# A change to a kernel

A Trainium2 kernel in Tile for eight cores. Each change is traced through the code before it is run; then its result is given, and at the end why.

## The inputs

From the reference program:

~~~python
kernel_name = 'mk_seq_preln_d1_jaxref_r4_332231'
_drawn_inputs = setup_float32
def setup_float32(seed: int=0):
    np.random.seed(seed)
    _w = jnp.asarray
    def _L0_attn_setup():
        import jax, jax.numpy as jnp
        import numpy as np
        B, S, QD = (2, 1024, 512)
        H, D = (32, 64)
        INNER = H * D
        key = jax.random.key(0)
        ks = jax.random.split(key, 6)
        scale = 1.0 / np.sqrt(QD)
        return {'hidden_states': jax.random.normal(ks[0], (B, S, QD), dtype=jnp.float32), 'Wq': jax.random.normal(ks[1], (QD, INNER), dtype=jnp.float32) * scale, 'Wk': jax.random.normal(ks[2], (QD, INNER), dtype=jnp.float32) * scale, 'Wv': jax.random.normal(ks[3], (QD, INNER), dtype=jnp.float32) * scale, 'Wo': jax.random.normal(ks[4], (INNER, QD), dtype=jnp.float32) * (1.0 / np.sqrt(INNER)), 'bo': jax.random.normal(ks[5], (QD,), dtype=jnp.float32) * 0.01}
    _L0_attn_in = _L0_attn_setup()
    def _L0_ffn_setup():
        import jax, jax.numpy as jnp
        import numpy as np
        E, TOP_K, D, H = (8, 2, 512, 352)
        B, S = (2, 512)
        key = jax.random.key(0)
        ks = jax.random.split(key, 8)
        x = jax.random.normal(ks[0], (B, S, D), dtype=jnp.float32)
        gate_w = jax.random.normal(ks[1], (E, D), dtype=jnp.float32) * (1.0 / np.sqrt(D))
        gate_b = jax.random.normal(ks[2], (E,), dtype=jnp.float32) * 0.01
        bias = jnp.zeros((E,), dtype=jnp.float32)
        w1 = jax.random.normal(ks[3], (E, H, D), dtype=jnp.float32) * (1.0 / np.sqrt(D))
        b1 = jax.random.normal(ks[4], (E, H), dtype=jnp.float32) * 0.01
        w2 = jax.random.normal(ks[5], (E, D, H), dtype=jnp.float32) * (1.0 / np.sqrt(H))
        b2 = jax.random.normal(ks[6], (E, D), dtype=jnp.float32) * 0.01
        return {'x': x, 'gate_w': gate_w, 'gate_b': gate_b, 'bias': bias, 'w1': w1, 'b1': b1, 'w2': w2, 'b2': b2}
    _L0_ffn_in = _L0_ffn_setup()
    _d = {'L0_attn_hidden_states': _L0_attn_in['hidden_states'], 'L0_attn_Wq': _L0_attn_in['Wq'], 'L0_attn_Wk': _L0_attn_in['Wk'], 'L0_attn_Wv': _L0_attn_in['Wv'], 'L0_attn_Wo': _L0_attn_in['Wo'], 'L0_attn_bo': _L0_attn_in['bo'], 'L0_ffn_gate_w': _L0_ffn_in['gate_w'], 'L0_ffn_gate_b': _L0_ffn_in['gate_b'], 'L0_ffn_bias': _L0_ffn_in['bias'], 'L0_ffn_w1': _L0_ffn_in['w1'], 'L0_ffn_b1': _L0_ffn_in['b1'], 'L0_ffn_w2': _L0_ffn_in['w2'], 'L0_ffn_b2': _L0_ffn_in['b2']}
    _x0 = _d['L0_attn_hidden_states']
    _d['L0_attn_hidden_states'] = jax.random.normal(jax.random.fold_in(jax.random.key(0), 1), (1, 2048, 512), dtype=_x0.dtype)
    del _x0
    return _d
def setup_float32(seed=0):
    import zlib
    import numpy as np
    out = dict(_drawn_inputs(seed))
    spreads = {'L0_ffn_bias': (0.0, 0.1)}
    factors = {'L0_ffn_b1': 8.0, 'L0_ffn_b2': 8.0}
    for name, (base, spread) in spreads.items():
        noise = np.random.default_rng([zlib.crc32(name.encode()), seed]).standard_normal(out[name].shape)
        drawn = base * np.exp(spread * noise) if base else spread * noise
        out[name] = jnp.asarray(drawn.astype(out[name].dtype))
    for name, factor in factors.items():
        out[name] = (out[name] * factor).astype(out[name].dtype)
    return out
def setup_inputs():
    return {k: jnp.asarray(v).astype(jnp.bfloat16) for k, v in setup_float32(0).items()}
~~~

## The kernel

This version passes the check below.

~~~python
from contextlib import ExitStack
from concourse import bass, mybir
from concourse.kernels.custom_comms.operand import get_peer_info
from concourse.libnrt import PhysicalAddress, logical_to_physical_core_id
F32 = mybir.dt.float32
BF16 = mybir.dt.bfloat16
U32 = mybir.dt.uint32
ALU = mybir.AluOpType
ACT = mybir.ActivationFunctionType
ENG = mybir.EngineType
CORES = ("core_a", "core_b", "hbm")
G = 2816
NT = 22
def first_of_chip(arm):
    rank = arm.logical % 8
    node = arm.node_id_4
    dst = PhysicalAddress.from_phys(logical_to_physical_core_id(arm.logical - rank, node), node)
    peer = get_peer_info(arm.pa, dst)
    mask, bits = 0, [b for b in range(16) if peer.peer_dma_mask >> b & 1][-8:]
    for b in bits:
        mask |= 1 << b
    assert len(bits) == 8
    return rank, dict(pid=peer.peer_pid, routing_id=peer.peer_routing_id, dma_engine_mask=mask)
def input_shard_spec():
    return {
        "L0_attn_hidden_states": (None, CORES, None),
        "L0_ffn_w1": (None, None, CORES),
        "L0_ffn_w2": (None, CORES, None),
    }
def kernel(tc, ins, outs):
    nc = tc.nc
    x_d = ins["L0_attn_hidden_states"]
    out_d = outs[0]
    def after(later, earlier, why):
        tc.add_manual_dep(later.ins, earlier.ins.name,
                          mybir.DependencyInfo(mybir.DependencyClass.Sync, mybir.DependencyReason.DATA), reason=why)
    def behind(later, earlier):
        tc.add_manual_dep(later.ins, earlier.ins.name,
                          mybir.DependencyInfo(mybir.DependencyClass.NoSync, mybir.DependencyReason.DATA),
                          reason="engine order")
    with ExitStack() as ctx:
        const = ctx.enter_context(tc.tile_pool(name="const", bufs=1))
        big = ctx.enter_context(tc.tile_pool(name="big", bufs=1))
        work = ctx.enter_context(tc.tile_pool(name="work", bufs=2))
        PS = bass.MemoryType.PSUM
        mm = ctx.enter_context(tc.tile_pool(name="mm", bufs=2, space=PS))
        nmp = ctx.enter_context(tc.tile_pool(name="nmp", bufs=2, space=PS))
        tpp = ctx.enter_context(tc.tile_pool(name="tpp", bufs=2, space=PS))
        dram = ctx.enter_context(tc.tile_pool(name="dram", bufs=1, space=bass.MemoryType.DRAM))
        ph1 = tc.alloc_tile_pool(name="ph1", bufs=1)
        kvr = [big.tile([128, 8, 65], BF16, name=f"kvr{g}") for g in range(2)]
        kvg = [big.tile([128, 8, 65], BF16, name=f"kvg{g}") for g in range(2)]
        w1a = big.tile([128, 4, G], BF16, name="w1a")
        w2a = big.tile([128, 8, NT, 64], BF16, name="w2a")
        OUT = ((0, 0, 512), (1, 0, 256), (1, 256, 256))
        og = [big.tile([128, 8, n], BF16, name=f"og{i}") for i, (_, _, n) in enumerate(OUT)]
        nc.scalar.preload_act_table_set("silu_and_others")
        warm = const.tile([128, 512], BF16, name="warm")
        warmed = nc.vector.memset(warm[:], 0.0)
        xs = [const.tile([128, 512], BF16, name=f"xs{t}") for t in range(2)]
        for t in range(2):
            nc.sync.dma_start(out=xs[t][:], in_=x_d[0, t * 128:(t + 1) * 128, :])
        w = {}
        def load_w2(e0, e1):
            for a in range(2):
                nc.sync.dma_start(out=w2s[64 * a:64 * a + 64, e0:e1, :],
                                  in_=ins["L0_ffn_w2"][4 * a + e0:4 * a + e1].rearrange("e d h -> d e h"))
        def load_w(nm, key, c, pool):
            tl = pool.tile([128, 4, 512], BF16, name=f"{nm}{c}")
            w[nm, c] = tl
            if c == 0 and pool is ph1:
                for k in (0, 2):
                    nc.sync.dma_start(
                        out=tl[:, k:k + 2, :],
                        in_=ins[key][k * 128:k * 128 + 256, 0:512].rearrange("(k p) n -> p k n", p=128))
                    if k == 0 and nm == "wk":
                        load_w2(0, 2)
                return None
            return nc.sync.dma_start(
                out=tl[:], in_=ins[key][:, c * 512:(c + 1) * 512].rearrange("(k p) n -> p k n", p=128))
        w1s = big.tile([128, 11, 2, 64], BF16, name="w1s")
        w2s = big.tile([128, 4, 352], BF16, name="w2s")
        load_w("wk", "L0_attn_Wk", 0, ph1)
        load_w("wv", "L0_attn_Wv", 0, ph1)
        last = None
        gw = const.tile([8, 512], BF16, name="gw")
        b1r = const.tile([128, 128], BF16, name="b1r")
        behind(nc.vector.memset(b1r[:], 0.0), warmed)
        bob = const.tile([128, 512], BF16, name="bob")
        gb2 = const.tile([128, 2, 8], BF16, name="gb2")
        for c in range(1, 4):
            load_w("wk", "L0_attn_Wk", c, ph1)
            if c == 1:
                load_w2(2, 4)
            if c == 2:
                for a in range(2):
                    nc.sync.dma_start(
                        out=w1s[:, :, a, :],
                        in_=ins["L0_ffn_w1"][4 * a:4 * a + 4].rearrange("e h d -> (e h) d").rearrange(
                            "(j p) d -> p j d", p=128))
            load_w("wv", "L0_attn_Wv", c, ph1)
            if c == 3:
                nc.sync.dma_start(out=gw[:], in_=ins["L0_ffn_gate_w"][:, :])
                nc.sync.dma_start(out=b1r[0:NT, :], in_=ins["L0_ffn_b1"][:, :].flatten().rearrange("(t p) -> t p", p=128))
                nc.sync.dma_start(out=bob[:], in_=ins["L0_attn_bo"][None, :].to_broadcast([128, 512]))
                nc.sync.dma_start(out=gb2[:, 0, :], in_=ins["L0_ffn_gate_b"][None, :].to_broadcast([128, 8]))
                nc.sync.dma_start(out=gb2[:, 1, :], in_=ins["L0_ffn_bias"][None, :].to_broadcast([128, 8]))
        for c in range(4):
            last = load_w("wq", "L0_attn_Wq", c, big)
        ident = const.tile([128, 128], BF16, name="ident")
        nc.gpsimd.memset(ident[:], 1.0)
        nc.gpsimd.affine_select(out=ident[:], in_=ident[:], pattern=[[1, 128]], base=0, channel_multiplier=-1,
                                compare_op=ALU.is_equal, fill=0.0)
        neghalf = const.tile([128, 1], F32, name="neghalf")
        nc.gpsimd.memset(neghalf[:], -0.5)
        half = const.tile([128, 1], F32, name="half")
        nc.gpsimd.memset(half[:], 0.5)
        def ln_stats(src):
            st = work.tile([128, 6], F32, name="st")
            mv = work.tile([128, 2], F32, name="mv")
            rs = work.tile([128, 2], F32, name="rs")
            nc.vector.bn_stats(out=st[:], in_=src)
            nc.vector.bn_aggr(out=mv[:], in_=st[:])
            nc.vector.tensor_scalar_add(rs[:, 1:2], mv[:, 1:2], 1e-5)
            nc.gpsimd.tensor_tensor(rs[:, 0:1], rs[:, 1:2], neghalf[:], ALU.pow)
            xc = work.tile([128, 4, 8, 16], F32, name="xc")
            nc.vector.tensor_scalar_sub(xc[:], src.rearrange("p (r k q) -> p k r q", r=8, k=4), mv[:, 0:1])
            return mv, rs, xc
        xnT = big.tile([128, 4, 256], BF16, name="xnT")
        xn = []
        rs1 = [const.tile([128, 1], F32, name=f"rs1{t}") for t in range(2)]
        clamp = [const.tile([128, 1], F32, name=f"clamp{t}") for t in range(2)]
        for t in range(2):
            junk = work.tile([128, 512], BF16, name="junk")
            mean = work.tile([128, 1], F32, name="mean")
            first = nc.vector.tensor_scalar(out=junk[:], in0=xs[t][:], scalar1=1.0 / 512, scalar2=None, op0=ALU.mult,
                                            op1=ALU.add, accum_out=mean[:])
            if t == 1:
                behind(first, centered)
            xn.append(work.tile([128, 512], BF16, name="xn"))
            centered = nc.vector.tensor_scalar_sub(xn[t][:], xs[t][:], mean[:, 0:1])
        vs, pows = [], []
        for t in range(2):
            st = work.tile([128, 6], F32, name="st")
            mv = work.tile([128, 2], F32, name="mv")
            behind(nc.vector.bn_stats(out=st[:], in_=xs[t][:]), centered)
            nc.vector.bn_aggr(out=mv[:], in_=st[:])
            vs.append(work.tile([128, 1], F32, name="v"))
            centered = nc.vector.tensor_scalar_add(vs[t][:], mv[:, 1:2], 1e-5)
            pows.append(nc.gpsimd.tensor_tensor(rs1[t][:], vs[t][:], neghalf[:], ALU.pow))
        for t in range(2):
            behind(nc.gpsimd.tensor_tensor(clamp[t][:], vs[t][:], half[:], ALU.pow), pows[1])
            nc.gpsimd.tensor_scalar_mul(clamp[t][:], clamp[t][:], 1e-6)
        K = [ph1.tile([128, 2048], BF16, name=f"K{t}") for t in range(2)]
        V = [ph1.tile([128, 16, 130], BF16, name=f"V{t}") for t in range(2)]
        for t in range(2):
            nc.gpsimd.memset(V[t][:].rearrange("p a (h e) -> p (a h) e", h=2)[:, :, 64:65], 1.0)
        sched = tc.manual_schedule(engines={ENG.PE})
        ctx.enter_context(sched)
        cc = ctx.enter_context(tc.collective(
            replica_groups=[list(range(8))],
            shared_outs=[kvr[0][:], kvr[1][:], kvg[0][:], kvg[1][:], w1a[:], w2a[:], *[o[:] for o in og]], sems=8))
        s_x0, s_x1, s_g1, s_w1, s_w2, *s_o = cc.sems
        ps = mm.tile([128, 512], F32, name="ps")
        for i in range(6):
            nc.tensor.matmul(ps[:], lhsT=warm[:, 0:128], rhs=warm[:], start=True, stop=True)
        def x_tr(t):
            tp = tpp.tile([128, 4, 128], BF16, name="tp")
            for k in range(4):
                nc.tensor.transpose(tp[:, k, :], xn[t][:, k * 128:(k + 1) * 128], ident[:])
            tok = slice(t * 128, t * 128 + 128)
            nc.scalar.copy(out=xnT[:, 0:2, tok], in_=tp[:, 0:2, :])
            return nc.scalar.copy(out=xnT[:, 2:4, tok], in_=tp[:, 2:4, :])
        pay = [big.tile([128, 8, 65], BF16, name=f"pay{g}") for g in range(2)]
        kvo = [big.tile([128, 65], BF16, name=f"kvo{g}") for g in range(2)]
        w2t = big.tile([128, NT, 64], BF16, name="w2t")
        w2sf = w2s[:].rearrange("p e h -> p (e h)")
        def proj_k(c):
            for t in range(2):
                if c < 2:
                    ps = nmp.tile([128, 512], F32, name="nm")
                else:
                    ps = mm.tile([128, 512], F32, name="ps")
                for k in range(4):
                    nc.tensor.matmul(ps[:], lhsT=xnT[:, k, t * 128:(t + 1) * 128], rhs=w["wk", c][:, k, :],
                                     start=k == 0, stop=k == 3)
                e = nc.scalar.activation(out=K[t][:, c * 512:(c + 1) * 512], in_=ps[:], func=ACT.Relu,
                                     scale=rs1[t][:, 0:1])
            return e
        def proj_v(c, gather=None):
            for t in range(2):
                ps = mm.tile([128, 512], F32, name="ps")
                for k in range(4):
                    nc.tensor.matmul(ps[:], lhsT=xnT[:, k, t * 128:(t + 1) * 128], rhs=w["wv", c][:, k, :],
                                     start=k == 0, stop=k == 3)
                e = nc.vector.tensor_scalar_mul(
                    V[t][:].rearrange("p a (h e) -> p (a h) e", h=2)[:, 8 * c:8 * c + 8, 0:64],
                    ps[:].rearrange("p (a e) -> p a e", a=8), rs1[t][:, 0:1])
                if gather is not None and t == 0:
                    n, _, red = gather(0)
                    behind(red, e)
                elif gather is not None:
                    behind(e, red)
            return gather and n
        def kvpairs(g):
            ps = nmp.tile([128, 2, 512], F32, name="nm")
            for c in range(2):
                for i in range(4):
                    p = 8 * g + 4 * c + i
                    for t in range(2):
                        for h in range(2):
                            nc.tensor.matmul(ps[64 * h:64 * h + 64, c, 65 * i:65 * i + 65],
                                             lhsT=K[t][:, p * 128 + 64 * h:p * 128 + 64 * h + 64],
                                             rhs=V[t][:, p, 65 * h:65 * h + 65], start=t == 0, stop=t == 1,
                                             tile_position=(0, 64 * h))
            nc.vector.tensor_copy(out=pay[g][:].rearrange("p (c a) e -> p c (a e)", c=2), in_=ps[:, :, 0:260])
        def kv_share(g):
            n = cc.remote_dma_broadcast_einops(kvr[g][:], pay[g][:], remote_sem=(s_x0, s_x1)[g],
                                               rearrange="R P S F -> S P R F")
            trig = cc.last_trigger
            if g:
                cc.wait_inc(s_x1, n_g0 + n, acquire=[kvg[0][:], kvr[1][:]])
            else:
                cc.wait_inc(s_x0, n, acquire=[kvr[0][:]])
            return trig
        def kv_gather(g):
            with nc.allow_low_precision("summed in fp32, then rounded to the matmul's bf16"):
                red = nc.vector.reduce_sum(out=kvo[g][:], in_=kvr[g][:].rearrange("p r c -> p c r"),
                                           axis=mybir.AxisListType.X)
            n = cc.remote_dma_broadcast_einops(kvg[g][:], kvo[g][:], remote_sem=(s_x1, s_g1)[g],
                                               repeat="R p c -> S p R c")
            last = cc.last_trigger
            if g:
                cc.wait_inc(s_g1, n, acquire=[kvg[1][:]])
            return n, last, red
        w1t = big.tile([128, 11, 128], BF16, name="w1t")
        HALVES = ((0, 6), (6, 11))
        W2_HALVES = ((0, 5), (5, 11))
        def w2_tr(b):
            lo, hi = W2_HALVES[b]
            if b:
                tp = tpp.tile([128, 6, 128], BF16, name="tp")
            else:
                tp = mm.tile([128, 6, 128], BF16, name="ps")
            for j in range(lo, hi):
                nc.tensor.transpose(tp[:, j - lo, :], w2sf[:, j * 128:(j + 1) * 128], ident[:])
            return tp
        def w2_copy(b, tp):
            lo, hi = W2_HALVES[b]
            return nc.scalar.copy(out=w2t[:].rearrange("p (a j) d -> p j a d", a=2)[:, lo:hi, :, :],
                           in_=tp[:, 0:hi - lo, :].rearrange("p j (a d) -> p j a d", a=2))
        def w1_tr(b):
            lo, hi = HALVES[b]
            tp = tpp.tile([128, 6, 128], BF16, name="tp")
            for j in range(lo, hi):
                nc.tensor.transpose(tp[:, j - lo, :], w1s[:, j, :, :].rearrange("p a d -> p (a d)"), ident[:])
            nc.vector.tensor_copy(out=w1t[:, lo:hi, :], in_=tp[:, 0:hi - lo, :])
        x_tr(0)
        last_x = x_tr(1)
        behind(w2_copy(0, w2_tr(0)), last_x)
        proj_k(0)
        proj_v(0)
        proj_k(1)
        proj_v(1)
        proj_k(2)
        kvpairs(0)
        share0 = kv_share(0)
        proj_v(2)
        proj_k(3)
        n_g0 = proj_v(3, kv_gather)
        n1 = 0
        def send_w1(kk, dep=None):
            a, k = divmod(kk, 4)
            n = cc.remote_dma_broadcast_einops(
                w1a[:, k, a * 1408:a * 1408 + 1408],
                w1t[16 * kk:16 * kk + 16, :, :].rearrange("p j c -> p (j c)"), remote_sem=s_w1,
                repeat="R p c -> S (R p) c")
            if dep is not None:
                after(cc.last_trigger, dep, "behind the loads")
            return n
        iota8 = const.tile([128, 8], F32, name="iota8")
        nc.gpsimd.iota(iota8[:], pattern=[[1, 8]], base=0, channel_multiplier=0, allow_small_or_imprecise_dtypes=True)
        xb = [const.tile([128, 512], F32, name=f"xb{t}") for t in range(2)]
        for t in range(2):
            behind(nc.gpsimd.tensor_add(xb[t][:], xs[t][:], bob[:]), share0)
        gb = const.tile([128, 8], F32, name="gb")
        nc.gpsimd.tensor_add(gb[:], gb2[:, 0, :], gb2[:, 1, :])
        gwp = const.tile([128, 4, 8, 16], BF16, name="gwp")
        nc.gpsimd.memset(gwp[:], 0.0)
        behind(nc.gpsimd.tensor_copy(out=gwp[0:8], in_=gw[:].rearrange("e (r k q) -> e k r q", r=8, k=4)), share0)
        cT = [const.tile([128, 128], BF16, name=f"cT{t}") for t in range(2)]
        cbl = [const.tile([128, 128], BF16, name=f"cbl{t}") for t in range(2)]
        for t in range(2):
            nc.gpsimd.memset(cbl[t][:], 0.0)
        gwT = const.tile([128, 4, 8], BF16, name="gwT")
        b1T = const.tile([128, NT], F32, name="b1T")
        def small_tr():
            tp = tpp.tile([128, 4 * 8 + NT], F32, name="tp")
            for k in range(4):
                nc.tensor.matmul(tp[:, 8 * k:8 * k + 8], lhsT=gwp[:, k, :, :].rearrange("e r q -> e (r q)"),
                                 rhs=ident[:, 0:8], start=True, stop=True)
            nc.tensor.matmul(tp[:, 32:32 + NT], lhsT=b1r[:], rhs=ident[:, 0:NT], start=True, stop=True)
            nc.vector.tensor_copy(out=gwT[:].rearrange("p a b -> p (a b)"), in_=tp[:, 0:32])
            nc.vector.tensor_copy(out=b1T[:], in_=tp[:, 32:32 + NT])
        qT = big.tile([128, 16, 256], BF16, name="qT")
        def qproj(j, between=lambda: None):
            ps = mm.tile([128, 2, 256], F32, name="ps")
            for i in range(2):
                if i:
                    between()
                p = 2 * j + i
                for k in range(4):
                    nc.tensor.matmul(ps[:, i, :], lhsT=w["wq", p // 4][:, k, (p % 4) * 128:(p % 4 + 1) * 128],
                                     rhs=xnT[:, k, :], start=k == 0, stop=k == 3)
            nc.scalar.activation(out=qT[:, 2 * j:2 * j + 2, :], in_=ps[:], func=ACT.Relu)
        qproj(0)
        kvpairs(1)
        ph1.release()
        ph2 = ctx.enter_context(tc.tile_pool(name="ph2", bufs=1, reuse_waits="tile"))
        wo = []
        for c in range(4):
            wo.append(big.tile([128, 4, 512], BF16, name=f"wo{c}"))
        def load_wo(c, dep=None):
            d = nc.sync.dma_start(
                out=wo[c][:],
                in_=ins["L0_attn_Wo"][c * 512:(c + 1) * 512, :].rearrange("(k p) n -> p k n", p=128))
            if dep is not None:
                after(d, dep, "behind the exchange")
            return d
        load_wo(0, kv_share(1))
        w1_tr(0)
        qproj(1)
        w1_tr(1)
        qproj(2)
        small_tr()
        n1 = send_w1(0)
        _, x2t, red = kv_gather(1)
        for c in range(1, 4):
            d = load_wo(c, x2t)
        for kk in range(1, 3):
            n1 += send_w1(kk)
        for kk in range(3, 8):
            n1 += send_w1(kk, d)
        cc.wait_inc(s_w1, n1, acquire=[w1a[:]])
        qproj(3)
        aT = [ph2.tile([128, 16, 128], BF16, name=f"aT{t}") for t in range(2)]
        aN = [ph2.tile([128, 16, 2, 64], BF16, name=f"aN{t}") for t in range(2)]
        def attn(*slots, first=None):
            ps = nmp.tile([128, 2, 512], F32, name="nm")
            i = 0
            for t, p0, n in slots:
                for p in range(p0, p0 + n):
                    for h in range(2):
                        nc.tensor.matmul(ps[:, h, 65 * i:65 * i + 65],
                                         lhsT=qT[64 * h:64 * h + 64, p, t * 128:(t + 1) * 128],
                                         rhs=kvg[p // 8][64 * h:64 * h + 64, p % 8, :], start=True, stop=True,
                                         tile_position=(64 * h, 0))
                    i += 1
            rc = work.tile([128, 2, 7], F32, name="rc")
            pv = ps[:, :, 0:65 * i].rearrange("p h (a e) -> p h a e", e=65)
            a = 0
            for t, p0, n in slots:
                e = nc.vector.tensor_scalar_max(rc[:, :, a:a + n], pv[:, :, a:a + n, 64], clamp[t][:, 0:1])
                a += n
            if first is not None:
                behind(e, first)
            nc.vector.reciprocal(rc[:, :, 0:i], rc[:, :, 0:i])
            a = 0
            for t, p0, n in slots:
                nc.vector.tensor_mul(aN[t][:, p0:p0 + n, :, :].rearrange("p a h e -> p h a e"),
                                     pv[:, :, a:a + n, 0:64],
                                     rc[:, :, a:a + n].unsqueeze(3).to_broadcast([128, 2, n, 64]))
                a += n
        def attn_tr(t, b):
            tp = tpp.tile([128, 8, 128], BF16, name="tp")
            for i in range(8):
                nc.tensor.transpose(tp[:, i, :], aN[t][:, b * 8 + i, :, :].rearrange("p h e -> p (h e)"), ident[:])
            for i, j in ((0, 2), (2, 4), (4, 8)):
                nc.scalar.copy(out=aT[t][:, b * 8 + i:b * 8 + j, :], in_=tp[:, i:j, :])
        x2 = [ph2.tile([128, 512], F32, name=f"x2{t}") for t in range(2)]
        xT = ph2.tile([128, 4, 2, 128], BF16, name="xT")
        xTl = ph2.tile([128, 4, 2, 128], BF16, name="xTl")
        cb = [ph2.tile([128, 8, 128], BF16, name=f"cb{t}") for t in range(2)]
        hs = ph2.tile([128, NT, 2, 128], BF16, name="hs")
        hw = ph2.tile([128, NT, 2, 128], BF16, name="hw")
        acc = {}
        def wo_mm(t, lo, hi):
            if lo == 0:
                acc[t] = mm.tile([128, 512], F32, name="ps")
            for p in range(lo, hi):
                nc.tensor.matmul(acc[t][:], lhsT=aT[t][:, p, :], rhs=wo[p // 4][:, p % 4, :],
                                 start=p == 0, stop=p == 15)
        hilo = {}
        gate = {}
        b2g = [[ph2.tile([128, 512], BF16, name=f"b2g{t}{j}") for j in range(2)] for t in range(2)]
        def ln2(t):
            nc.vector.tensor_add(x2[t][:], acc[t][:], xb[t][:])
            mv, rs, xc = ln_stats(x2[t][:])
            hi = work.tile([128, 4, 8, 16], BF16, name="hi")
            lo = work.tile([128, 4, 8, 16], BF16, name="lo")
            nc.vector.tensor_scalar_mul(hi[:], xc[:], rs[:, 0:1])
            nc.vector.scalar_tensor_tensor(out=lo[:], in0=xc[:], scalar=rs[:, 0:1], in1=hi[:], op0=ALU.mult,
                                           op1=ALU.subtract)
            hilo[t] = hi, lo
        def ln2_tr(t, which):
            src, dst = hilo[t][which], (xT, xTl)[which]
            tp = tpp.tile([128, 4, 128], BF16, name="tp")
            for k in range(4):
                nc.tensor.transpose(tp[:, k, :], src[:, k, :, :].rearrange("p r q -> p (r q)"), ident[:])
            if t == 0 and which == 0:
                nc.scalar.copy(out=dst[:, :, t, :], in_=tp[:])
            else:
                nc.vector.tensor_copy(out=dst[:, :, t, :], in_=tp[:])
        def score(t):
            sps = tpp.tile([128, 8], F32, name="tp")
            n = 0
            for src in (xT, xTl):
                for k in range(4):
                    nc.tensor.matmul(sps[:], lhsT=src[:, k, t, :], rhs=gwT[:, k, :], start=n == 0, stop=n == 7)
                    n += 1
            sc = work.tile([128, 8], F32, name="sc")
            nc.vector.tensor_add(sc[:], sps[:], gb[:])
            m8 = work.tile([128, 8], F32, name="m8")
            ix = work.tile([128, 8], U32, name="ix")
            ixf = work.tile([128, 2], F32, name="ixf")
            nc.vector.max(out=m8[:], in_=sc[:])
            df = work.tile([128, 1], F32, name="df")
            nc.vector.tensor_sub(df[:], m8[:, 0:1], m8[:, 1:2])
            nc.vector.max_index(out=ix[:], in_max=m8[:], in_values=sc[:])
            for j in range(2):
                nc.gpsimd.indirect_dma_start(b2g[t][j][:], None, ins["L0_ffn_b2"][:, :],
                                             bass.IndirectOffsetOnAxis(ap=ix[:, j:j + 1], axis=0))
            nc.vector.tensor_copy(out=ixf[:], in_=ix[:, 0:2])
            th = work.tile([128, 1], F32, name="th")
            nc.scalar.activation(out=th[:], in_=df[:], func=ACT.Tanh, scale=0.5)
            pp = work.tile([128, 2], F32, name="pp")
            nc.vector.tensor_scalar(out=pp[:, 0:1], in0=th[:], scalar1=0.5, scalar2=0.5, op0=ALU.mult, op1=ALU.add)
            nc.vector.tensor_scalar(out=pp[:, 1:2], in0=th[:], scalar1=-0.5, scalar2=0.5, op0=ALU.mult, op1=ALU.add)
            c1 = work.tile([128, 8], F32, name="c1")
            c2 = work.tile([128, 8], F32, name="c2")
            nc.vector.tensor_scalar(out=c1[:], in0=iota8[:], scalar1=ixf[:, 0:1], scalar2=pp[:, 0:1],
                                    op0=ALU.is_equal, op1=ALU.mult)
            nc.vector.tensor_scalar(out=c2[:], in0=iota8[:], scalar1=ixf[:, 1:2], scalar2=pp[:, 1:2],
                                    op0=ALU.is_equal, op1=ALU.mult)
            gate[t] = pp, nc.vector.tensor_add(cbl[t][:, 0:8], c1[:], c2[:])
        def add_b2(t, earlier):
            for j in range(2):
                behind(nc.vector.scalar_tensor_tensor(out=x2[t][:], in0=b2g[t][j][:], scalar=gate[t][0][:, j:j + 1],
                                                      in1=x2[t][:], op0=ALU.mult, op1=ALU.add), earlier)
        def comb_t(t):
            tp = tpp.tile([128, 128], BF16, name="tp")
            nc.tensor.transpose(tp[:], cbl[t][:], ident[:])
            nc.vector.tensor_copy(out=cT[t][:], in_=tp[:])
            cd = dram.tile([8, 128], BF16, name=f"cd{t}")
            nc.sync.dma_start(out=cd[:], in_=cT[t][0:8, :])
            nc.sync.dma_start(out=cb[t][:].rearrange("p e c -> p (e c)"),
                              in_=cd[:].rearrange("e c -> (e c)")[None, :].to_broadcast([128, 1024]))
        def s1(t, b):
            lo, hi = 4 * b, min(NT, 4 * b + 4)
            if b % 3 == 2:
                ps = nmp.tile([128, 4, 128], F32, name="nm")
            else:
                ps = mm.tile([128, 4, 128], F32, name="ps")
            for tt in range(lo, hi):
                for k in range(4):
                    nc.tensor.matmul(ps[:, tt - lo, :], lhsT=w1a[:, k, tt * 128:(tt + 1) * 128], rhs=xT[:, k, t, :],
                                     start=k == 0, stop=k == 3)
            for tt in range(lo, hi):
                nc.scalar.activation(out=hs[:, tt, t, :], in_=ps[:, tt - lo, :], func=ACT.Silu,
                                     bias=b1T[:, tt:tt + 1])
        def weigh(t):
            for tt in range(NT):
                e0, e1 = (tt * 128) // 352, (tt * 128 + 127) // 352
                last = nc.vector.tensor_mul(hw[:, tt, t, :], hs[:, tt, t, :], cb[t][:, e1, :])
                if e0 != e1:
                    a = e1 * 352 - tt * 128
                    last = nc.vector.tensor_mul(hw[0:a, tt, t, :], hs[0:a, tt, t, :], cb[t][0:a, e0, :])
            return last
        def s2(t, r0, r1):
            n = r1 - r0
            ps = nmp.tile([128, 2, 512], F32, name="nm")
            o = ps[:, 0, 0:64 * n]
            for tt in range(NT):
                nc.tensor.matmul(o.rearrange("p (r d) -> p r d", r=n), lhsT=hw[:, tt, t, :],
                                 rhs=w2a[:, r0:r1, tt, :], start=tt == 0, stop=tt == NT - 1)
            i = t + (t and r0 // 4)
            out = og[i][:, 0, 64 * r0 - OUT[i][1]:64 * r1 - OUT[i][1]]
            nc.vector.tensor_add(out, o, x2[t][:, 64 * r0:64 * r1])
        def emit(*pieces):
            for arm in tc.SwitchCoreId([ENG.Pool, ENG.SP], n=256):
                rank, route = first_of_chip(arm)
                for i, c0, c1 in pieces:
                    t, o0, n = OUT[i]
                    if rank:
                        cc.remote_dma(og[i][:, rank, c0:c1], og[i][:, 0, c0:c1], remote_sem=s_o[i], **route)
                    elif c1 == n:
                        cc.wait_inc(s_o[i], 56 * sum(p[0] == i for p in pieces), acquire=[og[i][:]])
                        nc.sync.dma_start(
                            out=out_d[0, :, o0:o0 + n].rearrange("(r t p) d -> t p r d", r=8, t=2)[t], in_=og[i][:])
        attn((0, 0, 6), first=red)
        attn((1, 0, 6))
        qproj(4)
        qproj(5)
        qproj(6, lambda: (attn((0, 6, 4)), attn((1, 6, 4))))
        qproj(7)
        attn_tr(0, 0)
        w2_copy(1, w2_tr(1))
        attn((0, 10, 6))
        attn((1, 10, 6))
        wo_mm(0, 0, 4)
        attn_tr(1, 0)
        n2 = cc.remote_dma_broadcast_einops(
            w2a[:].rearrange("p r a b -> p r (a b)"), w2t[:].rearrange("p a b -> p (a b)"), remote_sem=s_w2,
            repeat="R p c -> S p R c")
        cc.wait_inc(s_w2, n2, acquire=[w2a[:]])
        wo_mm(0, 4, 7)
        attn_tr(0, 1)
        attn_tr(1, 1)
        wo_mm(0, 7, 16)
        ln2(0)
        wo_mm(1, 0, 13)
        ln2_tr(0, 0)
        wo_mm(1, 13, 15)
        ln2_tr(0, 1)
        wo_mm(1, 15, 16)
        s1(0, 0)
        score(0)
        ln2(1)
        s1(0, 1)
        s1(0, 2)
        s1(0, 3)
        ln2_tr(1, 0)
        s1(0, 4)
        ln2_tr(1, 1)
        comb_t(0)
        s1(0, 5)
        score(1)
        s1(1, 0)
        s1(1, 1)
        s1(1, 2)
        comb_t(1)
        add_b2(0, gate[1][1])
        weigh(0)
        s1(1, 3)
        s1(1, 4)
        s1(1, 5)
        s2(0, 0, 4)
        s2(0, 4, 8)
        add_b2(1, weigh(1))
        s2(1, 0, 4)
        s2(1, 4, 7)
        s2(1, 7, 8)
        emit((0, 0, 256), (0, 256, 512), (1, 0, 256), (2, 0, 192), (2, 192, 256))
~~~

## The check

Each version is built for the chip and then run in the instruction-level simulator with its race detector on. The run must end, and the outputs must be finite and agree with the reference within bounds. A version can fail by a data race, a semaphore race, a deadlock, NaN or inf, wrong values, a read of memory that it has not written, or a refusal by the build. The simulator fills memory that was never written with NaN and refuses most reads of bytes that still belong to an earlier tile. Tile gives a tile its slot at its first write; tiles of one tag take their slots in the order in which the code first writes them, while other ready work may be reordered; a deadlock over slots is found when the kernel is built. The race detector takes semaphore waits and drains, with what follows from them, as order. Queue order serves between TensorE's matmuls and transposes, except in the row-tile case below; on another engine it does not order a compute instruction's write after an earlier compute instruction's read, whatever the distance. It also counts as data races, when nothing orders them, two engines on one PSUM bank and 32-partition quadrant, reads included; two matmuls from different row tiles of one tiling mode into one bank and quadrant; and two Pool instructions in which different Q7 cores both read or both write the same 16 partitions, the cores being counted from each operand's start partition. A wait on an engine's compute instruction covers its earlier compute instructions. Most reads of SBUF or PSUM bytes last written under another tensor's name are refused, padding included.

## Change 1, to the kernel above

~~~diff
--- before.py
+++ after.py
@@ -49,7 +49,8 @@
         dram = ctx.enter_context(tc.tile_pool(name="dram", bufs=1, space=bass.MemoryType.DRAM))
         ph1 = tc.alloc_tile_pool(name="ph1", bufs=1)
         kvr = [big.tile([128, 8, 65], BF16, name=f"kvr{g}") for g in range(2)]
-        kvg = [big.tile([128, 8, 65], BF16, name=f"kvg{g}") for g in range(2)]
+        zg = [big.tile([128, 8, 2], BF16, name=f"zg{g}") for g in range(2)]
+        mg = [big.tile([128, 8, 512], BF16, name=f"mg{g}") for g in range(2)]
         w1a = big.tile([128, 4, G], BF16, name="w1a")
         w2a = big.tile([128, 8, NT, 64], BF16, name="w2a")
         OUT = ((0, 0, 512), (1, 0, 256), (1, 256, 256))
@@ -82,7 +83,6 @@
         w2s = big.tile([128, 4, 352], BF16, name="w2s")
         load_w("wk", "L0_attn_Wk", 0, ph1)
         load_w("wv", "L0_attn_Wv", 0, ph1)
-        last = None
         gw = const.tile([8, 512], BF16, name="gw")
         b1r = const.tile([128, 128], BF16, name="b1r")
         behind(nc.vector.memset(b1r[:], 0.0), warmed)
@@ -105,8 +105,12 @@
                 nc.sync.dma_start(out=bob[:], in_=ins["L0_attn_bo"][None, :].to_broadcast([128, 512]))
                 nc.sync.dma_start(out=gb2[:, 0, :], in_=ins["L0_ffn_gate_b"][None, :].to_broadcast([128, 8]))
                 nc.sync.dma_start(out=gb2[:, 1, :], in_=ins["L0_ffn_bias"][None, :].to_broadcast([128, 8]))
+        wom = big.tile([128, 2, 512], BF16, name="wom")
+        pid = nc.sync.partition_id()
+        for g in range(2):
+            nc.sync.dma_start(out=wom[:, g, :], in_=ins["L0_attn_Wo"][bass.ds(pid * 128 + 1024 * g, 128), :])
         for c in range(4):
-            last = load_w("wq", "L0_attn_Wq", c, big)
+            load_w("wq", "L0_attn_Wq", c, big)
         ident = const.tile([128, 128], BF16, name="ident")
         nc.gpsimd.memset(ident[:], 1.0)
         nc.gpsimd.affine_select(out=ident[:], in_=ident[:], pattern=[[1, 128]], base=0, channel_multiplier=-1,
@@ -115,6 +119,20 @@
         nc.gpsimd.memset(neghalf[:], -0.5)
         half = const.tile([128, 1], F32, name="half")
         nc.gpsimd.memset(half[:], 0.5)
+        hmask = const.tile([128, 2], BF16, name="hmask")
+        nc.gpsimd.memset(hmask[:], 0.0)
+        nc.gpsimd.memset(hmask[0:64, 0:1], 1.0)
+        nc.gpsimd.memset(hmask[64:128, 1:2], 1.0)
+        sel = const.tile([128, 8, 128], BF16, name="sel")
+        nc.gpsimd.memset(sel[:], 1.0)
+        s64 = sel[:].rearrange("r p c -> r (p c)")
+        nc.gpsimd.affine_select(out=s64, in_=s64, pattern=[[1, 1024]], base=0, channel_multiplier=-64,
+                                compare_op=ALU.is_ge, fill=0.0)
+        nc.gpsimd.affine_select(out=s64, in_=s64, pattern=[[-1, 1024]], base=63, channel_multiplier=64,
+                                compare_op=ALU.is_ge, fill=0.0)
+        rb = [const.tile([128, 2, 128], BF16, name=f"rb{g}") for g in range(2)]
+        for g in range(2):
+            nc.gpsimd.memset(rb[g][:], 0.0)
         def ln_stats(src):
             st = work.tile([128, 6], F32, name="st")
             mv = work.tile([128, 2], F32, name="mv")
@@ -159,8 +177,8 @@
         ctx.enter_context(sched)
         cc = ctx.enter_context(tc.collective(
             replica_groups=[list(range(8))],
-            shared_outs=[kvr[0][:], kvr[1][:], kvg[0][:], kvg[1][:], w1a[:], w2a[:], *[o[:] for o in og]], sems=8))
-        s_x0, s_x1, s_g1, s_w1, s_w2, *s_o = cc.sems
+            shared_outs=[kvr[0][:], kvr[1][:], zg[0][:], zg[1][:], mg[0][:], mg[1][:], w1a[:], w2a[:], *[o[:] for o in og]], sems=9))
+        s_x0, s_x1, s_g1, s_m1, s_w1, s_w2, *s_o = cc.sems
         ps = mm.tile([128, 512], F32, name="ps")
         for i in range(6):
             nc.tensor.matmul(ps[:], lhsT=warm[:, 0:128], rhs=warm[:], start=True, stop=True)
@@ -219,20 +237,40 @@
                                                rearrange="R P S F -> S P R F")
             trig = cc.last_trigger
             if g:
-                cc.wait_inc(s_x1, n_g0 + n, acquire=[kvg[0][:], kvr[1][:]])
+                cc.wait_inc(s_x1, n_g0 + n, acquire=[zg[0][:], kvr[1][:]])
             else:
                 cc.wait_inc(s_x0, n, acquire=[kvr[0][:]])
             return trig
+        zb = [big.tile([128, 2], BF16, name=f"zb{g}") for g in range(2)]
+        kvd = [big.tile([128, 2, 64], BF16, name=f"kvd{g}") for g in range(2)]
+        kvt = [big.tile([128, 128], BF16, name=f"kvt{g}") for g in range(2)]
+        mo = [big.tile([128, 512], BF16, name=f"mo{g}") for g in range(2)]
         def kv_gather(g):
             with nc.allow_low_precision("summed in fp32, then rounded to the matmul's bf16"):
                 red = nc.vector.reduce_sum(out=kvo[g][:], in_=kvr[g][:].rearrange("p r c -> p c r"),
                                            axis=mybir.AxisListType.X)
-            n = cc.remote_dma_broadcast_einops(kvg[g][:], kvo[g][:], remote_sem=(s_x1, s_g1)[g],
+            z = nc.vector.tensor_mul(zb[g][:], kvo[g][:, 64:65].to_broadcast([128, 2]), hmask[:])
+            n = cc.remote_dma_broadcast_einops(zg[g][:], zb[g][:], remote_sem=(s_x1, s_g1)[g],
                                                repeat="R p c -> S p R c")
             last = cc.last_trigger
+            d = nc.vector.tensor_mul(kvd[g][:], kvo[g][:, 0:64].unsqueeze(1).to_broadcast([128, 2, 64]),
+                                     hmask[:].unsqueeze(2).to_broadcast([128, 2, 64]))
             if g:
-                cc.wait_inc(s_g1, n, acquire=[kvg[1][:]])
-            return n, last, red
+                cc.wait_inc(s_g1, n_m0 + n, acquire=[mg[0][:], zg[1][:]])
+            return n, last, d
+        def kv_tr(g):
+            tp = tpp.tile([128, 128], BF16, name="tp")
+            nc.tensor.transpose(tp[:], kvd[g][:].rearrange("p h e -> p (h e)"), ident[:])
+            nc.vector.tensor_copy(out=kvt[g][:], in_=tp[:])
+        def kv_wo(g):
+            ps = mm.tile([128, 512], F32, name="ps")
+            nc.tensor.matmul(ps[:], lhsT=kvt[g][:], rhs=wom[:, g, :], start=True, stop=True)
+            nc.scalar.copy(out=mo[g][:], in_=ps[:])
+            n = cc.remote_dma_broadcast_einops(mg[g][:], mo[g][:], remote_sem=(s_g1, s_m1)[g],
+                                               repeat="R p c -> S p R c")
+            if g:
+                cc.wait_inc(s_m1, n, acquire=[mg[1][:]])
+            return n
         w1t = big.tile([128, 11, 128], BF16, name="w1t")
         HALVES = ((0, 6), (6, 11))
         W2_HALVES = ((0, 5), (5, 11))
@@ -317,66 +355,44 @@
         kvpairs(1)
         ph1.release()
         ph2 = ctx.enter_context(tc.tile_pool(name="ph2", bufs=1, reuse_waits="tile"))
-        wo = []
-        for c in range(4):
-            wo.append(big.tile([128, 4, 512], BF16, name=f"wo{c}"))
-        def load_wo(c, dep=None):
-            d = nc.sync.dma_start(
-                out=wo[c][:],
-                in_=ins["L0_attn_Wo"][c * 512:(c + 1) * 512, :].rearrange("(k p) n -> p k n", p=128))
-            if dep is not None:
-                after(d, dep, "behind the exchange")
-            return d
-        load_wo(0, kv_share(1))
+        kv_share(1)
         w1_tr(0)
+        kv_tr(0)
         qproj(1)
+        n_m0 = kv_wo(0)
         w1_tr(1)
         qproj(2)
         small_tr()
-        n1 = send_w1(0)
-        _, x2t, red = kv_gather(1)
-        for c in range(1, 4):
-            d = load_wo(c, x2t)
-        for kk in range(1, 3):
+        kv_gather(1)
+        n1 = 0
+        for kk in range(3):
             n1 += send_w1(kk)
-        for kk in range(3, 8):
-            n1 += send_w1(kk, d)
-        cc.wait_inc(s_w1, n1, acquire=[w1a[:]])
-        qproj(3)
-        aT = [ph2.tile([128, 16, 128], BF16, name=f"aT{t}") for t in range(2)]
-        aN = [ph2.tile([128, 16, 2, 64], BF16, name=f"aN{t}") for t in range(2)]
-        def attn(*slots, first=None):
-            ps = nmp.tile([128, 2, 512], F32, name="nm")
-            i = 0
-            for t, p0, n in slots:
-                for p in range(p0, p0 + n):
-                    for h in range(2):
-                        nc.tensor.matmul(ps[:, h, 65 * i:65 * i + 65],
-                                         lhsT=qT[64 * h:64 * h + 64, p, t * 128:(t + 1) * 128],
-                                         rhs=kvg[p // 8][64 * h:64 * h + 64, p % 8, :], start=True, stop=True,
-                                         tile_position=(64 * h, 0))
-                    i += 1
-            rc = work.tile([128, 2, 7], F32, name="rc")
-            pv = ps[:, :, 0:65 * i].rearrange("p h (a e) -> p h a e", e=65)
-            a = 0
-            for t, p0, n in slots:
-                e = nc.vector.tensor_scalar_max(rc[:, :, a:a + n], pv[:, :, a:a + n, 64], clamp[t][:, 0:1])
-                a += n
-            if first is not None:
-                behind(e, first)
-            nc.vector.reciprocal(rc[:, :, 0:i], rc[:, :, 0:i])
-            a = 0
-            for t, p0, n in slots:
-                nc.vector.tensor_mul(aN[t][:, p0:p0 + n, :, :].rearrange("p a h e -> p h a e"),
-                                     pv[:, :, a:a + n, 0:64],
-                                     rc[:, :, a:a + n].unsqueeze(3).to_broadcast([128, 2, n, 64]))
-                a += n
-        def attn_tr(t, b):
-            tp = tpp.tile([128, 8, 128], BF16, name="tp")
-            for i in range(8):
-                nc.tensor.transpose(tp[:, i, :], aN[t][:, b * 8 + i, :, :].rearrange("p h e -> p (h e)"), ident[:])
-            for i, j in ((0, 2), (2, 4), (4, 8)):
-                nc.scalar.copy(out=aT[t][:, b * 8 + i:b * 8 + j, :], in_=tp[:, i:j, :])
+        qn = ph2.tile([128, 16, 2, 128], BF16, name="qn")
+        rT = [ph2.tile([128, 2, 128], BF16, name=f"rT{g}") for g in range(2)]
+        def den(g):
+            ps = tpp.tile([128, 2, 8, 2], F32, name="tp")
+            for t in range(2):
+                for p in range(8):
+                    nc.tensor.matmul(ps[:, t, p, :], lhsT=qT[:, 8 * g + p, t * 128:(t + 1) * 128],
+                                     rhs=zg[g][:, p, :], start=True, stop=True)
+            r32 = work.tile([128, 2, 8, 2], F32, name="r32")
+            for t in range(2):
+                nc.vector.tensor_scalar_max(r32[:, t], ps[:, t], clamp[t][:, 0:1])
+            with nc.allow_low_precision("a factor of a bf16 matmul operand"):
+                nc.vector.reciprocal(rb[g][:, :, 0:16], r32[:].rearrange("p t a h -> p t (a h)"))
+        def den_tr(g):
+            tp = tpp.tile([128, 2, 128], BF16, name="tp")
+            for t in range(2):
+                nc.tensor.transpose(tp[:, t, :], rb[g][:, t, :], ident[:])
+            nc.vector.tensor_copy(out=rT[g][:], in_=tp[:])
+        def spread(p0):
+            ps = nmp.tile([128, 4, 2, 128], F32, name="nm")
+            for p in range(p0, p0 + 4):
+                nc.tensor.matmul(ps[:, p - p0, :, :], lhsT=sel[:, p % 8, :], rhs=rT[p // 8][:], start=True, stop=True)
+            for i in (0, 2):
+                nc.vector.tensor_mul(qn[:, p0 + i:p0 + i + 2, :, :],
+                                     qT[:, p0 + i:p0 + i + 2, :].rearrange("p a (t c) -> p a t c", t=2),
+                                     ps[:, i:i + 2, :, :])
         x2 = [ph2.tile([128, 512], F32, name=f"x2{t}") for t in range(2)]
         xT = ph2.tile([128, 4, 2, 128], BF16, name="xT")
         xTl = ph2.tile([128, 4, 2, 128], BF16, name="xTl")
@@ -388,7 +404,7 @@
             if lo == 0:
                 acc[t] = mm.tile([128, 512], F32, name="ps")
             for p in range(lo, hi):
-                nc.tensor.matmul(acc[t][:], lhsT=aT[t][:, p, :], rhs=wo[p // 4][:, p % 4, :],
+                nc.tensor.matmul(acc[t][:], lhsT=qn[:, p, t, :], rhs=mg[p // 8][:, p % 8, :],
                                  start=p == 0, stop=p == 15)
         hilo = {}
         gate = {}
@@ -497,28 +513,34 @@
                         cc.wait_inc(s_o[i], 56 * sum(p[0] == i for p in pieces), acquire=[og[i][:]])
                         nc.sync.dma_start(
                             out=out_d[0, :, o0:o0 + n].rearrange("(r t p) d -> t p r d", r=8, t=2)[t], in_=og[i][:])
-        attn((0, 0, 6), first=red)
-        attn((1, 0, 6))
+        kv_tr(1)
         qproj(4)
-        qproj(5)
-        qproj(6, lambda: (attn((0, 6, 4)), attn((1, 6, 4))))
+        den(0)
+        kv_wo(1)
+        for kk in range(3, 8):
+            n1 += send_w1(kk)
+        cc.wait_inc(s_w1, n1, acquire=[w1a[:]])
+        qproj(5, lambda: den_tr(0))
+        spread(0)
+        qproj(6)
+        spread(4)
         qproj(7)
-        attn_tr(0, 0)
         w2_copy(1, w2_tr(1))
-        attn((0, 10, 6))
-        attn((1, 10, 6))
-        wo_mm(0, 0, 4)
-        attn_tr(1, 0)
         n2 = cc.remote_dma_broadcast_einops(
             w2a[:].rearrange("p r a b -> p r (a b)"), w2t[:].rearrange("p a b -> p (a b)"), remote_sem=s_w2,
             repeat="R p c -> S p R c")
         cc.wait_inc(s_w2, n2, acquire=[w2a[:]])
-        wo_mm(0, 4, 7)
-        attn_tr(0, 1)
-        attn_tr(1, 1)
-        wo_mm(0, 7, 16)
+        wo_mm(0, 0, 4)
+        den(1)
+        wo_mm(0, 4, 8)
+        den_tr(1)
+        wo_mm(1, 0, 1)
+        spread(8)
+        spread(12)
+        wo_mm(1, 1, 4)
+        wo_mm(0, 8, 16)
         ln2(0)
-        wo_mm(1, 0, 13)
+        wo_mm(1, 4, 13)
         ln2_tr(0, 0)
         wo_mm(1, 13, 15)
         ln2_tr(0, 1)
~~~

### Trace

1. The diff, in order.
 - `kvg` becomes `zg` [128,8,2] and `mg` [128,8,512].
 - `last` goes.
 - `wom` is loaded with a `partition_id` offset.
 - `hmask`, `sel` and `rb` are made on Pool.
 - `shared_outs` and `sems=9` change, with a new `s_m1`.
 - `kv_gather` shares masked sums, and `kv_tr`/`kv_wo` are added (tags `tp`, `ps`).
 - The `wo` loads and their `after` edges go.
 - The send loop and `qproj(3)` block is rewritten.
 - `attn`/`attn_tr` become `den`/`den_tr`/`spread`, with `qn` and `rT`.
 - `wo_mm` reads `qn` and `mg`.
 - The closing emission order is rewritten.

2. Semaphores: does the unpacking agree? `s_x0, s_x1, s_g1, s_m1, s_w1, s_w2, *s_o` takes 6, and `OUT` needs 3, so 9 fits. `s_x1` collects zg0 and kvr1, awaited once as `n_g0 + n`. `s_g1` collects mg0 and zg1, awaited once as `n_m0 + n`. `n_m0 = kv_wo(0)` runs before `kv_gather(1)`, so the name exists. `s_m1` has mg1 alone. Each wait asks for the whole sum. Closed.

3. `kv_gather` now returns `d` in place of `red`. In `proj_v(3, kv_gather)` the multiply `d` is put behind the t=0 eviction, and the t=1 eviction behind `d`. The edges run e0, d, e1 on one engine, with no cycle. `zb` reads `kvo` after the reduction. `hmask` is written in full before its halves are set.

4. Does `wom` select the right rows? For rank r and g the rows start at 128r + 1024g, which is pair p = 8g + r. `kvr[g]` on rank r holds that pair. `wo_mm` reads `mg[p // 8][:, p % 8, :]`, the same pair. The block-diagonal `kvd`, transposed, serves as lhsT, so `mo` is KV times Wo. The algebra holds.

5. Is `sel` right? The two `affine_select` calls keep flat column f with 64r <= f <= 64r+63. With r = 2p+h this is the 64-column block of pair p, head h. `rb[g][:, :, 0:16]` is flattened as (a h), the same r. Columns 16 to 127 of `rb` come from its memset, and after `den_tr` every row of `rT` is written. Closed.

6. Pool neighbours: `nc.gpsimd.memset(hmask[64:128, 1:2], 1.0)` starts at partition 64, so by the check's count core 0 serves partitions 64–79, while in `sel[:]` core 4 does. Is there an order between those memsets? They share no bytes, and the printed lines contain no explicit edge between them. The Trainium skill's GPSIMD page says consecutive Pool instructions are not a barrier between Q7 cores. Whether the builder adds a wait is not printed, so this stays a possible race. The overlapping `hmask[:]` memset is a tracked write-after-write.

7. PSUM: `spread` uses [128,4,2,128] fp32 = 4096 B, two banks of an `nm` slot. Each matmul writes 1024 B, so p0 and p0+1 fill bank 0 and the next two bank 1. The Vector reads `ps[:, 0:2]` and `ps[:, 2:4]` each stay in one bank. `den` takes 128 B of a `tp` bank. Every matmul in these starts and stops alone, so clearing written-bits of neighbours loses no accumulation. Closed for banks.

8. Slots: `acc[0]` opens in `wo_mm(0, 0, 4)` and `acc[1]` in `wo_mm(1, 0, 1)`, two `ps` slots. Before `ln2(0)` only `den`, `den_tr` and `spread` follow, using `tp` and `nm`. `s1(0,0)` asks for `ps` after `wo_mm(0, 8, 16)` and `ln2(0)`, which frees `acc[0]`. No cycle appears. In SBUF, 16 KiB of `wo` and 16 KiB of `aT`/`aN` go against about 14 KiB net for `mg`, 8 KiB for `qn` and a few small tiles, so the pressure does not rise.

9. Who writes `qT` before its readers? `qproj(j)` ends in `nc.scalar.activation(out=qT[:, 2 * j:2 * j + 2, :], ...)`. The needed calls are j = 0 to 7, covering pairs 0 to 15.
 - Kept before the rewritten block: `qproj(0)` (pairs 0,1), `qproj(1)` (2,3), `qproj(2)` (4,5).
 - In the new emission: `qproj(4)` (8,9), `qproj(5)` (10,11), `qproj(6)` (12,13), `qproj(7)` (14,15).
 - `qproj(3)` stands only on a removed line, beside the old `cc.wait_inc(s_w1, ...)`. The new code moves that wait after `kv_wo(1)` but has no `qproj(3)`.
 Could another line write pairs 6 and 7? `spread` writes `qn`, not `qT`, and no memset touches `qT`. None does.

10. First reader: `den(0)` loops t = 0,1 and p = 0 to 7 with `lhsT=qT[:, 8 * g + p, t * 128:(t + 1) * 128]`. At t=0, p=0 the operand is `qT[:, 0, 0:128]`, written. At p=5 it is pair 5, written by `qproj(2)`. At p=6 it is `qT[:, 6, 0:128]`, which nobody wrote. p=7 is the same, and t=1 repeats it. `spread(4)` later reads pairs 6 and 7 again. `qT` belongs to `big` with one buffer and a name of its own, so no earlier data is valid there. If the read were let through, the NaN fill would reach `ps`.

11. Order of the remaining new readers: `kv_tr(1)` follows `kv_gather(1)`, `den(0)` reads `zg[0]` acquired in `kv_share(1)`, and `wo_mm` over p 8 to 15 reads `mg[1]` after `kv_wo(1)`. These have writers and waits.

12. Weighing: the Pool memset at partition 64 comes earlier in time but is only a possible race. The unwritten `qT` pairs 6 and 7 are certain on every schedule, since no instruction produces them. The forecast is a failure at `den(0)`, on a read of never-written memory, with NaN as its close relative should only the value be noticed.

Verdict before the run: it reads memory that it has not written, or goes out of bounds (chance of passing: 2 in 100).

### Result

The version read memory that it had not written, or went out of bounds.

~~~text
concourse.bass_interp.WorkerFailure: Worker process crashed during simulation: 1 (exit code 1), 4 (exit code 1), 5 (exit code 1), 7 (exit code 1), 8 (exit code 1)
Worker 1 raised RuntimeError: Attempt to read data for sbuf tensor qT_444 (id: 92) accessed memory that's uninitialized
(The other workers' errors are in this exception's `raised`, and on stderr.)
~~~

## Trying a fix

Steps 9 and 10 found it: the message's `qT_444` (id 92) is `qT`, whose pairs 6 and 7 lost their writer `qproj(3)`, and `den(0)` is the likely reader. The call returns in the closing emission, before the first `qT` reader.

~~~diff
--- before.py
+++ after.py
@@ -514,4 +514,5 @@
                         nc.sync.dma_start(
                             out=out_d[0, :, o0:o0 + n].rearrange("(r t p) d -> t p r d", r=8, t=2)[t], in_=og[i][:])
+        qproj(3)
         kv_tr(1)
         qproj(4)
~~~

With `qproj(3)` back, the calls 0 to 7 write all 16 pairs of `qT`, and pairs 6 and 7 are written before `den(0)` and `spread(4)` read them. It adds no SBUF tile and takes one `ps` slot, released by its activation, so no slot cycle arises. The remaining risk is a fault hidden so far, above all the Pool memset of `hmask` that starts at partition 64; that and rounding keep the forecast below certainty. Chance of passing: 82 in 100.

The patched version passed the check.

The run confirms the cause: with `qproj(3)` ahead of `kv_tr(1)`, all 16 pairs of `qT` have a writer and the check passes; the patched version was not run on a chip. The patch cures the fault, since the missing queries are now computed, and it gives up no part of the change. The call could as well stand after the send loop `for kk in range(3):`, near its old place.

## Why change 1 failed

The rule comes from the check: a version can fail by a read of memory that it has not written. `qproj(j)` is the only writer of `qT`. Before the change, `qproj(3)` stood after `cc.wait_inc(s_w1, n1, acquire=[w1a[:]])`, so all eight calls were made. The change carried that wait on to a later place, but not the call.

A chip would be harmed too (not run): the failing version computes no query for heads 12 to 15, so their part of the attention output would come from whatever those bytes held.

The trace in hindsight. The forecast of a failure was right. Step 9 decided it by matching the `qproj` calls against pairs 0 to 15; step 10 followed the gap to `den(0)` at p = 6.

Step 8 is false where it says "only `den`, `den_tr` and `spread` follow": `wo_mm(0, 4, 8)`, `wo_mm(1, 1, 4)` and `wo_mm(0, 8, 16)` follow as well. They reuse the open `acc` tiles, so its finding about slots stands. Its "the pressure does not rise" is wrong by about 350 bytes: it adds up tiles across pools, but `ph2` lies where `ph1` was, and with `aT`/`aN` gone `ph1` is the larger of the two.

The doubt of step 6, the Pool memsets of `hmask` and `sel`, is settled for the checker: the patched version keeps those lines and passes. For the chip that pass settles nothing.

To carry over. When a block is rewritten and its calls are dealt out again, list each call that fills a slice of a shared tile and match the list against every index that the new readers take; here one of eight `qproj` calls was dropped with its block.
